# Gated and relational graph layers, each followed by top-two expert routing

A Trainium2 kernel in raw Bass, and a series of changes to it. Each change is traced through the code, then its result is given.

The kernel runs a gated graph layer and a relational graph layer over tokens held in `X`, and follows each with a feed-forward block in which every token goes to two of eight experts. `label_rows` appends an id and a share to each row of `ROWS`, and `send_rows` scatters the rows into `slots` in DRAM, whose other rows keep a copy of `EMPTY`. In `experts` the sync queue loads blocks of 512 rows into six buffers, the tensor, scalar and vector engines compute them through three-deep rings, and the GpSimd queue scatters `ys` by id into `results`. `fetch` reads `results` back in token order, and `mix` adds both choices to `X`. Counting semaphores such as `y_sb`, `y_stored` and `labelled` order the queues.

## The inputs

The reference program's inputs, by name, type and shape:

~~~text
x: float32 [128, 64, 128]
adj: int32 [128, 64, 64]
nodemask: float32 [128, 64]
L0_gnn_weight: float32 [3, 128, 128]
L0_gnn_w_ih: float32 [384, 128]
L0_gnn_w_hh: float32 [384, 128]
L0_gnn_b_ih: float32 [384]
L0_gnn_b_hh: float32 [384]
L0_ffn_Wg: float32 [8, 128]
L0_ffn_bg: float32 [8]
L0_ffn_W1: float32 [8, 512, 128]
L0_ffn_b1: float32 [8, 512]
L0_ffn_W2: float32 [8, 128, 512]
L0_ffn_b2: float32 [8, 128]
L1_gnn_W_fwd: float32 [128, 128]
L1_gnn_W_bwd: float32 [128, 128]
L1_gnn_W_loop: float32 [128, 128]
L1_gnn_Wg_fwd: float32 [128, 128]
L1_gnn_Wg_bwd: float32 [128, 128]
L1_gnn_Wg_loop: float32 [128, 128]
L1_gnn_b_fwd: float32 [39, 128]
L1_gnn_b_bwd: float32 [39, 128]
L1_gnn_b_loop: float32 [1, 128]
L1_gnn_bg_fwd: float32 [39, 128]
L1_gnn_bg_bwd: float32 [39, 128]
L1_gnn_bg_loop: float32 [1, 128]
L1_ffn_Wr: float32 [128, 8]
L1_ffn_br: float32 [8]
L1_ffn_ln_g: float32 [8, 128]
L1_ffn_ln_b: float32 [8, 128]
L1_ffn_W1: float32 [8, 128, 512]
L1_ffn_b1: float32 [8, 512]
L1_ffn_W2: float32 [8, 512, 128]
L1_ffn_b2: float32 [8, 128]
~~~

## The kernel

This version passes the check below. Parts that the changes do not touch are left out, as marked.

~~~python
from contextlib import ExitStack
import concourse.bass as bass
from concourse import mybir
F32 = mybir.dt.float32
F16 = mybir.dt.float16
I32 = mybir.dt.int32
ALU = mybir.AluOpType
ACT = mybir.ActivationFunctionType
AX_X = mybir.AxisListType.X
P = 128
NODES = 64
E = 8
HID = 512
CH = HID // P
LAYERS = 3
QUAD = 4
GT = 4
GW = GT * P
BLK = 512
RING = 3
XRING = 6
ROW = 2 * P + 4
RELS = 39
AS = 16.0
WS = 64.0
PS = AS * WS
EPS = 1e-5
BIG = 3.0e38
def flat(ap):
    return ap.rearrange("p a b -> p (a b)")
def wait_from(eng, sem, value):
    if not isinstance(value, int) or value > 0:
        eng.wait_ge(sem, value)
# ... lines 34 to 37 left out
def program(nc, ins, out):
    TOK = ins["x"].shape[0] * NODES
    NT = TOK // P
    NG = NT // GT
    NBLK = 2 * TOK // BLK + E - 1
    NBLK += -NBLK % RING
    x_v = ins["x"].rearrange("(t g) n d -> (g n) t d", g=2)
    out_v = out.rearrange("(t g) n d -> (g n) t d", g=2)
    adj_v = ins["adj"].rearrange("(t g) s n -> (g s) t n", g=2)
    with ExitStack() as ctx:
        def sb(name, shape, dt, c=ctx):
            return c.enter_context(nc.sbuf_tensor(name, shape, dt))
        slots = [nc.dram_tensor(f"slots{m}", [NBLK * BLK, ROW // 2], I32).ap() for m in range(2)]
        kept = [nc.dram_tensor(f"kept{m}", [P, 2 * E * HID], F16).ap() for m in range(2)]
        results = [nc.dram_tensor(f"results{m}", [2 * TOK, P], F32).ap() for m in range(2)]
        X = sb("X", [P, NT, P], F32)
        ADJ = sb("ADJ", [P, NT, NODES], I32)
        MASK = sb("MASK", [P, NT, P], F16)
        W1 = sb("W1", [P, 2, E * HID], F16)
        W2 = sb("W2", [P, 2, E * CH * P], F16)
        EMPTY = W1[:, 0, 0:GT * ROW].rearrange("p (r c) -> p r c", r=GT)
        ROWS32 = sb("ROWS", [P, NT, ROW // 2], I32)
        ROWS = ROWS32[:, :, :].bitcast(F16)
        ident = sb("ident", [P, P], F16)
        identf = sb("identf", [P, P], F32)
        before = sb("before", [P, P], F16)
        ones = sb("ones", [P, P], F16)
        ones16 = sb("ones16", [1, P], F16)
        hold = sb("hold", [P, 1], F32)
        mhalf = sb("mhalf", [P, GT], F32)
        revidx = sb("revidx", [P, E], F32)
        WHH = sb("WHH", [P, 2, 3 * P], F16)
        WIH = sb("WIH", [P, LAYERS, 2, 3 * P], F16)
        dest = WIH[:, 1, 0, 0:2 * NT].bitcast(I32)
        WREL = sb("WREL", [P, 3, 2, 2 * P], F16)
        WGATE = sb("WGATE", [P, 2, 2, E], F16)
        VT = sb("VT", [P, 96], F32)
# ... lines 75 to 78 left out
        S = sb("S", [P, NT, E], F32)
        prob = sb("prob", [P, 2, NT], F32)
        pos = sb("pos", [P, 2, NT], I32)
        owner = sb("owner", [P, NBLK], I32)
        general = sb("general", [P, 1], I32)
        C_B1A, C_B1B, C_LNG, C_LNB, C_IH, C_HH, C_WG = 0, 32, 64, 72, 80, 83, 86
        NV = C_WG + E
        banks = [ctx.enter_context(nc.psum_tensor(f"bank{i}", [P, 512], F32)) for i in range(8)]
        dma_sems = [ctx.enter_context(nc.semaphore(f"indexed{i}")) for i in range(8)]
        zeroed = ctx.enter_context(nc.semaphore("slots_zeroed"))
# ... lines 89 to 108 left out
        def _(pool):
            first = used[0]
            for a, b in zip(used, used[1:] + [None]):
                if b != a + 1:
                    pool.sem_clear(range(first, a + 1))
                    first = b
def setup(nc, ins, k):
    X, ADJ, MASK = k["X"], k["ADJ"], k["MASK"]
    banks, VT, NT, NBLK = k["banks"], k["VT"], k["NT"], k["NBLK"]
    ident, identf = k["ident"], k["identf"]
    with ExitStack() as ctx:
        def sb(name, shape, dt):
            return ctx.enter_context(nc.sbuf_tensor(name, shape, dt))
        def sem(name):
            return ctx.enter_context(nc.semaphore(name))
        V = sb("V", [P, P], F32)
        SM = sb("SM", [P, 15, P], F32)
        ST = sb("ST", [P, 12, P], F32)
# ... lines 127 to 140 left out
        EMPTY = k["EMPTY"]
# ... lines 142 to 169 left out
        NSMALL = nsmall[0]
        @block.gpsimd
        def _(pool):
            pool.memset(EMPTY[:, :, :], 0.0).then_inc(pchain, 1)
            pool.memset(ident[:, :], 0.0).then_inc(pchain, 1)
            pool.memset(identf[:, :], 0.0).then_inc(pchain, 1)
# ... lines 176 to 191 left out
        def _(act):
            act.dma_start(ADJ[:, :, :], k["adj_v"]).then_inc(adj_loaded, 16)
        @block.tensor
        def _(pe):
            pe.wait_ge(consts, 4)
            pe.wait_ge(loaded, NSMALL)
            pe.wait_ge(vchain, 1)
            pe.transpose(banks[0][:, 0:k["NV"]], V[0:k["NV"], :], identf[0:k["NV"], 0:k["NV"]]).then_inc(small_ps, 1)
            for n, src in enumerate([0, 1, 2, 3, 4, 5, 6, 7, 8, 12, 13, 14]):
                pe.transpose(banks[1 + n // 4][:, n % 4 * P:(n % 4 + 1) * P], SM[:, src, :],
                             identf[:, :]).then_inc(small_ps, 1)
            pe.wait_ge(small_sb, 4)
            for l in range(LAYERS):
                pe.matmul(banks[l][:, 0:3 * P], ST[:, 6 + l, :], flat(ST[:, 0:3, :]),
                          start=True, stop=True).then_inc(small_ps, 1)
            pe.wait_ge(small_sb, 7)
            for n in range(3):
                pe.matmul(banks[n][:, 0:P], SM[:, 9 + n, :], ST[:, 9 + n, :], start=True, stop=True)
                pe.transpose(banks[n][:, P:2 * P], SM[:, 9 + n, :], identf[:, :]).then_inc(small_ps, 1)
# ... lines 211 to 263 left out
def part_norm(dve, k, x_of, st, mv, sems, n):
# ... lines 265 to 274 left out
    dve.wait_ge(aggr_done, n)
    dve.tensor_scalar(mv[:, :, 1], mv[:, :, 1], EPS, None, ALU.add).then_inc(var_done, 1)
def root(pool, k, mv, rstd, sems, n):
    pool.wait_ge(sems[2], n)
# ... lines 279 to 301 left out
def first_norm(nc, k):
    X, ROWS, NG = k["X"], k["ROWS"], k["NG"]
    with ExitStack() as ctx:
        def sb(name, shape):
            return [ctx.enter_context(nc.sbuf_tensor(f"n_{name}{p}", shape, F32)) for p in range(2)]
        norm, st, mv, rstd = sb("norm", [P, GT, P]), sb("st", [P, GT, 6]), sb("mv", [P, GT, 2]), sb("rstd", [P, GT])
        lns = [ctx.enter_context(nc.semaphore("n_" + n)) for n in ("stats", "aggr", "var", "rstd", "norm")]
        hi, lo = (ctx.enter_context(nc.semaphore("n_" + n)) for n in ("hi", "lo"))
        block = ctx.enter_context(nc.Block())
        @block.vector
        def _(dve):
            def stats(g, p):
                part_norm(dve, k, lambda q: tile_of(X, GT * g + q), st[p], mv[p], lns, g + 1)
            def norms(g, p):
                wait_from(dve, hi, g - 1)
                finish_norm(dve, lambda q: tile_of(X, GT * g + q), lambda q: norm[p][:, q, :], mv[p], rstd[p], lns, g + 1)
            def los(g, p):
                dve.wait_ge(hi, g + 1)
                rows = tiles_of(ROWS, GT * g, GT)
                lo_part(dve, rows[:, :, P:2 * P], norm[p][:, :, :], rows[:, :, 0:P]).then_inc(lo, 1)
            staggered(dve, NG, 2, [(0, stats), (2, los), (1, norms)])
        @block.scalar
        def _(act):
            def his(g, p):
                act.wait_ge(lns[4], g + 1)
                act.activation(tiles_of(ROWS, GT * g, GT)[:, :, 0:P], norm[p][:, :, :], ACT.Copy, scale=AS).then_inc(hi, 1)
            staggered(act, NG, 2, [(0, his)])
        @block.gpsimd
        def _(pool):
            staggered(pool, NG, 2, [(0, lambda g, p: root(pool, k, mv[p], rstd[p], lns, g + 1))])
def gated_graph(nc, k):
    X, MASK, ROWS, WHH, WIH = k["X"], k["MASK"], k["ROWS"], k["WHH"], k["WIH"]
    ident, gru_b, banks = k["ident"], k["gru_b"], k["banks"]
    QUADS = k["NG"] // QUAD
    PER = LAYERS * QUAD
    with ExitStack() as ctx:
        def sb(name, shape, dt):
            return ctx.enter_context(nc.sbuf_tensor(name, shape, dt))
        def sem(name):
            return ctx.enter_context(nc.semaphore("a_" + name))
# ... lines 342 to 344 left out
        H = [sb(f"a_H{p}", [P, GW], F32) for p in four]
        two = range(2)
        agg = [sb(f"a_agg{j}", [P, 2, GW], F16) for j in two]
        R = [sb(f"a_R{j}", [P, GW], F32) for j in two]
        Z = [sb(f"a_Z{j}", [P, GW], F32) for j in two]
        Y = [sb(f"a_Y{j}", [P, GW], F32) for j in two]
        N = [sb(f"a_N{j}", [P, GW], F32) for j in two]
        T = [sb(f"a_T{j}", [P, GW], F32) for j in two]
        XH = [sb(f"a_XH{j}", [P, GW], F32) for j in two]
# ... lines 354 to 360 left out
        AG, TR = banks[0:2], banks[2:4]
        BR, BZ, BH, BN = banks[4:8]
# ... lines 363 to 366 left out
                for s in range(PER):
                    step(PER * it + s, it, s // QUAD, s % QUAD)
            turns(eng, QUADS, quad)
        def has(m):
            return not isinstance(m, int) or m >= 0
        LAST = PER * QUADS
        block = ctx.enter_context(nc.Block())
        @block.sync
        def _(sp):
            for slots in k["slots"]:
                rows = slots.rearrange("(n p r) c -> n p (r c)", p=P, r=GT)
                for n in range(k["NBLK"]):
                    sp.dma_start(rows[n], flat(k["EMPTY"][:, :, :]).bitcast(I32)).then_inc(k["zeroed"], 16)
        @block.tensor
        def _(pe):
            def h_parts(n, p):
                wait_from(pe, r_sb, n)
                passes(pe, BR[:, :], lambda s: WHH[:, s, 0:P], lambda s: hT[p][:, s, :], True, False)
                wait_from(pe, t1, n)
                passes(pe, BH[:, :], lambda s: WHH[:, s, 2 * P:], lambda s: hT[p][:, s, :], True, True)
                wait_from(pe, y_sb, n)
                passes(pe, BZ[:, :], lambda s: WHH[:, s, P:2 * P], lambda s: hT[p][:, s, :], True, False)
            def agg_parts(n, l, j):
                pe.wait_ge(agg_lo, n + 1)
                passes(pe, BR[:, :], lambda s: WIH[:, l, s, 0:P], lambda s: agg[j][:, s, :], False, True)\
                    .then_inc(r_ps, 1)
                wait_from(pe, t2, n)
                passes(pe, BN[:, :], lambda s: WIH[:, l, s, 2 * P:], lambda s: agg[j][:, s, :], True, True)\
                    .then_inc(n_ps, 1)
                passes(pe, BZ[:, :], lambda s: WIH[:, l, s, P:2 * P], lambda s: agg[j][:, s, :], False, True)\
                    .then_inc(z_ps, 1)
            def aggregate(it, l, p):
                for q in range(GT):
                    t = GT * (QUAD * it + p) + q
                    for s in range(2):
                        h = tok[p][:, s, q, :] if l else tile_of(ROWS, t)[:, s * P:(s + 1) * P]
                        i = pe.matmul(AG[p % 2][:, q * P:(q + 1) * P], h, tile_of(MASK, t),
                                      start=(q == 0 and s == 0), stop=(s == 1), skip_group_check=True)
# ... lines 405 to 410 left out
            def start(g, p):
                for q in range(GT):
                    for s in range(2):
                        i = pe.matmul(TR[p % 2][:, q * P:(q + 1) * P], tile_of(ROWS, GT * g + q)[:, s * P:(s + 1) * P],
                                      ident[:, :], start=(q == 0 and s == 0), stop=(s == 1), skip_group_check=True)
                i.then_inc(start_ps, 1)
# ... lines 417 to 449 left out
        def _(act):
# ... lines 451 to 468 left out
            def new(n, j):
                act.wait_ge(t2, n + 1)
                act.activation(N[j][:, :], T[j][:, :], ACT.Tanh, bias=gru_b[:, 2:3], scale=1 / PS).then_inc(n_sb, 1)
            def hi(n, p):
                act.wait_ge(h_new, n + 1)
# ... lines 474 to 494 left out
        def _(dve):
            def end(g, p):
                xg = flat(tiles_of(X, GT * g, GT))
                dve.wait_ge(end_ps, g + 1)
                dve.scalar_tensor_tensor(out=XH[p % 2][:, :], in0=AGh[p % 2][:, 0, :], scalar=1 / AS, in1=xg,
                                         op0=ALU.mult, op1=ALU.add).then_inc(x_half, 1)
                dve.wait_ge(x_half, g + 1)
                dve.scalar_tensor_tensor(out=xg, in0=AGh[p % 2][:, 1, :], scalar=1 / AS, in1=XH[p % 2][:, :],
                                         op0=ALU.mult, op1=ALU.add).then_inc(x_new, 1)
            def begin(g, p):
                dve.wait_ge(start_hi, g + 1)
                dve.tensor_tensor(hT[p][:, 1, :], H[p][:, :], hT[p][:, 0, :], ALU.subtract).then_inc(start_lo, 1)
            def inner(n, j):
                dve.wait_ge(r_sb, n + 1)
                dve.scalar_tensor_tensor(out=T[j][:, :], in0=BH[:, :], scalar=gru_b[:, 3:4], in1=R[j][:, :],
                                         op0=ALU.add, op1=ALU.mult).then_inc(t1, 1)
                dve.wait_ge(n_ps, n + 1)
                dve.wait_ge(t1, n + 1)
                dve.tensor_tensor(T[j][:, :], T[j][:, :], BN[:, :], ALU.add).then_inc(t2, 1)
            def state(n, j, p):
                dve.wait_ge(n_sb, n + 1)
                dve.wait_ge(y_sb, n + 1)
                dve.scalar_tensor_tensor(out=T[j][:, :], in0=N[j][:, :], scalar=AS, in1=Y[j][:, :],
                                         op0=ALU.mult, op1=ALU.mult).then_inc(u_sb, 1)
                dve.wait_ge(zh_sb, n + 1)
                dve.wait_ge(u_sb, n + 1)
# ... lines 521 to 547 left out
        def _(pool):
            def step(m, it, l, p):
                if l == 0:
                    pool.wait_ge(start_H, QUAD * it + p + 1)
                pool.wait_ge(z_sb, m + 1)
                pool.tensor_tensor(Z[p % 2][:, :], Z[p % 2][:, :], H[p][:, :], ALU.mult).then_inc(zh_sb, 1)
            quads(pool, step)
def router(nc, k):
    X, ROWS, S, WGATE, NG, ident, banks = k["X"], k["ROWS"], k["S"], k["WGATE"], k["NG"], k["ident"], k["banks"]
    with ExitStack() as ctx:
        def sb(name, shape, dt=F32):
            return [ctx.enter_context(nc.sbuf_tensor(f"s_{name}{p}", shape, dt)) for p in range(2)]
        def sem(name):
            return ctx.enter_context(nc.semaphore("s_" + name))
# ... lines 562 to 565 left out
        TB, SC = banks[0:4], banks[4:6]
        block = ctx.enter_context(nc.Block())
        @block.vector
        def _(dve):
            def stats(g, p):
                part_norm(dve, k, lambda q: tile_of(X, GT * g + q), st[p], mv[p], lns, g + 1)
            def norms(g, p):
                wait_from(dve, hi, g - 1)
                finish_norm(dve, lambda q: tile_of(X, GT * g + q), lambda q: norm[p][:, q, :], mv[p], rstd[p], lns, g + 1)
            def los(g, p):
                dve.wait_ge(hi, g + 1)
                rows = tiles_of(ROWS, GT * g, GT)
                lo_part(dve, rows[:, :, P:2 * P], norm[p][:, :, :], rows[:, :, 0:P]).then_inc(lo, 1)
            def scores(g, p):
                dve.wait_ge(s_ps, g + 1)
                dve.tensor_tensor(tiles_of(S, GT * g, GT), SC[p][:, 0:GT * E].rearrange("p (q e) -> p q e", e=E),
                                  k["gate_b"][:, 0:1, :].to_broadcast([P, GT, E]), ALU.add).then_inc(score, 1)
            staggered(dve, NG, 2, [(0, stats), (2, los), (4, scores), (1, norms)])
        @block.scalar
        def _(act):
            def his(g, p):
                act.wait_ge(lns[4], g + 1)
                act.activation(tiles_of(ROWS, GT * g, GT)[:, :, 0:P], norm[p][:, :, :], ACT.Copy, scale=AS).then_inc(hi, 1)
            def turned(g, p):
                act.wait_ge(t_ps, g + 1)
                wait_from(act, s_ps, g - 1)
                for s in range(2):
                    act.activation(xT[p][:, s, :], TB[2 * p + s][:, :], ACT.Copy).then_inc(hi_T, 1)
            staggered(act, NG, 2, [(2, turned), (0, his)])
        @block.tensor
        def _(pe):
            def turn(g, p):
                pe.wait_ge(lo, g + 1)
                wait_from(pe, hi_T, 2 * (g - 1))
                for s in range(2):
                    for q in range(GT):
                        i = pe.matmul(TB[2 * p + s][:, q * P:(q + 1) * P],
                                      tile_of(ROWS, GT * g + q)[:, s * P:(s + 1) * P], ident[:, :],
                                      start=(q == 0), stop=True, skip_group_check=True)
                i.then_inc(t_ps, 1)
            def scores(g, p):
                pe.wait_ge(hi_T, 2 * (g + 1))
                wait_from(pe, score, g - 1)
                for q in range(GT):
                    i = passes(pe, SC[p][:, q * E:(q + 1) * E], lambda s: xT[p][:, s, q * P:(q + 1) * P],
                               lambda s: WGATE[:, 0, s, :], q == 0, True)
                i.then_inc(s_ps, 1)
            staggered(pe, NG, 2, [(0, turn), (1, scores)])
        @block.gpsimd
        def _(pool):
            staggered(pool, NG, 2, [(0, lambda g, p: root(pool, k, mv[p], rstd[p], lns, g + 1))])
def route(nc, k, tag):
    S, prob, pos, owner, revidx, banks = k["S"], k["prob"], k["pos"], k["owner"], k["revidx"], k["banks"]
    NT, NBLK = k["NT"], k["NBLK"]
    with ExitStack() as ctx:
        def sb(name, shape, dt):
            return ctx.enter_context(nc.sbuf_tensor("r" + tag + name, shape, dt))
        def sem(name):
            return ctx.enter_context(nc.semaphore("r" + tag + name))
# ... lines 625 to 640 left out
        MAXB = NT * P // BLK
        block = ctx.enter_context(nc.Block())
        @block.gpsimd
        def _(pool):
            pool.iota(steps[:, :], pattern=[[1, 2 * NBLK]], base=0, channel_multiplier=0,
                      allow_small_or_imprecise_dtypes=True).then_inc(iota_done, 1)
            pool.iota(k["dest"], pattern=[[P, NT]], base=0, channel_multiplier=1)
        @block.vector
        def _(dve):
# ... lines 650 to 691 left out
            link(dve.tensor_tensor(ends[:, :, :],
                                   steps[:, 0:NBLK].rearrange("p (m o) -> p m o", o=1).to_broadcast([P, NBLK, E]),
                                   nblk[c][:, :].rearrange("p (o e) -> p o e", o=1).to_broadcast([P, NBLK, E]), ALU.is_ge))
            link(dve.tensor_reduce(who_b[:, :], ends[:, :, :], AX_X, ALU.add))
            dve.tensor_scalar(owner[:, :], who_b[:, :], float(E - 1), None, ALU.min)
            link(dve.tensor_tensor(nown[:, :], nblk[c][:, :], nown[:, :], ALU.subtract))
            link(dve.tensor_scalar(nown[:, :], nown[:, :], float(BLK), None, ALU.mult))
            link(dve.tensor_tensor(pre[a][:, :, :], pre[a][:, :, :], counts[:, :, :], ALU.subtract))
            link(dve.tensor_tensor(pre[a][:, :, :], pre[a][:, :, :], by_e(nown[:, :]), ALU.add))
            link(dve.tensor_tensor(pre[a][:, :, :], pre[a][:, :, :],
                                   banks[0][:, 0:NT * E].rearrange("p (t e) -> p t e", e=E), ALU.add))
            for n in range(2):
                link(dve.tensor_tensor(tmp[:, :, :], hot[n][:, :, :], pre[a][:, :, :], ALU.mult))
                link(dve.tensor_reduce(posf[:, n, :], tmp[:, :, :], AX_X, ALU.add))
            dve.tensor_copy(flat(pos[:, :, :]), flat(posf[:, :, :]))
        @block.tensor
        def _(pe):
            pe.wait_ge(picked, 1)
            pe.matmul(banks[0][:, 0:NT * E], k["before"][:, :], flat(both[:, :, :]), start=True, stop=True)\
                .then_inc(ranked, 1)
            pe.matmul(banks[1][:, 0:NT * E], k["ones"][:, :], flat(both[:, :, :]), start=True, stop=True)\
                .then_inc(ranked, 1)
        @block.scalar
        def _(act):
            act.wait_ge(picked, 2)
            act.activation(prob[:, 0, :], gap[:, :], ACT.Sigmoid, scale=1 / PS)
            act.activation(prob[:, 1, :], gap[:, :], ACT.Sigmoid, scale=-1 / PS)
def label_rows(dve, k, c, h, labelled):
    NT = k["NT"]
    part = slice(h * NT // 2, (h + 1) * NT // 2)
    ids = k["ROWS32"][:, part, P:P + 1]
    shares = k["ROWS32"][:, part, P + 1:P + 2].bitcast(F32)
    one = lambda a: a.rearrange("p (t o) -> p t o", o=1)
    dve.tensor_scalar(ids, one(k["dest"][:, part]), c * NT * P, None, ALU.add)
    dve.tensor_copy(shares, one(k["prob"][:, c, part])).then_inc(labelled, 1)
def label_all(dve, k, labelled, sent):
    for h in range(2):
        label_rows(dve, k, 0, h, labelled)
    for h in range(2):
        dve.wait_ge(sent[h], 16 * (k["NT"] // 2))
        label_rows(dve, k, 1, h, labelled)
def send_rows(pool, k, slots, labelled, sent):
    H = k["NT"] // 2
    for c in range(2):
        for h in range(2):
            pool.wait_ge(labelled, 2 * c + h + 1)
            for t in range(h * H, (h + 1) * H):
                pool.indirect_dma_start(
                    out=slots, out_offset=bass.IndirectOffsetOnAxis(ap=k["pos"][:, c, t:t + 1], axis=0),
                    in_=k["ROWS32"][:, t, :], in_offset=None).then_inc(sent[h], 16)
    for h in range(2):
        pool.wait_ge(sent[h], 32 * H)
def scatter_reload(nc, k, sent):
    with ExitStack() as ctx:
        back = ctx.enter_context(nc.semaphore("weights_back"))
        labelled = ctx.enter_context(nc.semaphore("labelled2"))
        block = ctx.enter_context(nc.Block())
        @block.gpsimd
        def _(pool):
            send_rows(pool, k, k["slots"][1], labelled, sent)
        @block.vector
        def _(dve):
            label_all(dve, k, labelled, sent)
        @block.sync
        def _(sp):
            for n, w in enumerate((k["W1"], k["W2"])):
                sp.dma_start(w[:, :, :].rearrange("p s n -> p (s n)"), k["kept"][n]).then_inc(back, 16)
            sp.wait_ge(back, 32)
def scatter_weights(nc, ins, k, sent):
    W1, W2, VT, MASK, ADJ, banks, ident, NT = (k[n] for n in ("W1", "W2", "VT", "MASK", "ADJ", "banks", "ident", "NT"))
    with ExitStack() as ctx:
        def sb(name, shape, dt):
            return ctx.enter_context(nc.sbuf_tensor("w_" + name, shape, dt))
        def sem(name):
            return ctx.enter_context(nc.semaphore("w_" + name))
        N = E * HID
        stage = [sb(f"stage{m}", [P, N], F32) for m in range(2)]
        SPL = sb("SPL", [P, 2, N], F16)
        G = SPL[:, :, :].rearrange("p s n -> p (s n)").bitcast(F32)
        H = N // 2
        OUT = sb("OUT", [P, 2, H], F16)
# ... lines 773 to 784 left out
        def _(pool):
            pool.memset(onesf, 1.0).then_inc(ones_set, 1)
            pool.wait_ge(k["zeroed"], 2 * k["NBLK"] * 16)
            send_rows(pool, k, k["slots"][0], labelled, sent)
        @block.sync
        def _(sp):
            sp.dma_start(stage[0][:, :].rearrange("p (n d) -> p n d", d=P),
                         ins["L0_ffn_W1"].rearrange("e (c p) d -> p (e c) d", p=P)).then_inc(loaded[0], 16)
            sp.dma_start(stage[1][:, :].rearrange("p (e h) -> p e h", e=E),
                         ins["L0_ffn_W2"].rearrange("e d h -> d e h")).then_inc(loaded[1], 16)
            sp.wait_ge(lo, 1)
            sp.dma_start(stage[0][:, :].rearrange("p (e h) -> p e h", e=E),
                         ins["L1_ffn_W1"].rearrange("e d h -> d e h")).then_inc(loaded[0], 16)
            sp.wait_ge(lo, 2)
            sp.dma_start(stage[1][:, :].rearrange("p (n d) -> p n d", d=P),
                         ins["L1_ffn_W2"].rearrange("e (c p) d -> p (e c) d", p=P)).then_inc(loaded[1], 16)
            for c in range(4):
                sp.wait_ge(lo2, c + 1)
                sp.dma_start(k["kept"][c // 2].rearrange("p (s n) -> p s n", s=2)[:, :, c % 2 * H:(c % 2 + 1) * H],
                             OUT[:, :, :]).then_inc(stored, 16)
            sp.wait_ge(stored, 64)
        @block.scalar
        def _(act):
            for m, W in enumerate((W1, W2)):
                act.wait_ge(loaded[m], 16)
                if m:
                    act.wait_ge(t_ps, 16)
                act.activation(SPL[:, 0, :], stage[m][:, :], ACT.Copy, scale=WS).then_inc(hi, 1)
                for b in range(16 * m, 16 * m + 16):
                    act.wait_ge(t_ps, b + 1)
                    act.activation(W[:, b // 8 % 2, (b % 8) * 512:(b % 8 + 1) * 512],
                                   banks[4 + b % 4][:, 0:256].bitcast(F16), ACT.Copy).then_inc(t_sb, 1)
            act.wait_ge(gained, 1)
            act.wait_ge(counted, 1)
            for c in range(4):
                if c == 2:
                    act.wait_ge(loaded[1], 32)
                if c:
                    act.wait_ge(stored, 16 * c)
                act.activation(OUT[:, 0, :], half_of(c), ACT.Copy, scale=WS).then_inc(hi2, 1)
# ... lines 825 to 845 left out
        def _(dve):
            def part(out, src, first):
                return dve.scalar_tensor_tensor(out=out, in0=src, scalar=WS, in1=first, op0=ALU.mult, op1=ALU.subtract)
            for h in range(2):
                label_rows(dve, k, 0, h, labelled)
            for n, step in enumerate((
                    lambda: dve.tensor_scalar(few, flat(ADJ[:, :, :]), 1, RELS + 2, ALU.max, ALU.min),
                    lambda: dve.tensor_scalar(few, few, 21.0, None, ALU.subtract),
                    lambda: dve.tensor_tensor(few, few, few, ALU.mult),
                    lambda: dve.tensor_scalar(few, few, 400.0, None, ALU.is_lt))):
                step().then_inc(chain, 1)
                dve.wait_ge(chain, n + 1)
            dve.tensor_reduce(cnt[:, :], few, AX_X, ALU.add).then_inc(counted, 1)
            for m in range(2):
                dve.wait_ge(hi, m + 1)
                part(SPL[:, 1, :], stage[m][:, :], SPL[:, 0, :]).then_inc(lo, 1)
            for h in range(2):
                half = slice(h * NODES, (h + 1) * NODES)
                dve.tensor_scalar(MASK[half, :, half], ADJ[half, :, :], 1, None, ALU.is_equal)
            dve.wait_ge(t_ps, 32)
            dve.wait_ge(loaded[0], 32)
            for e in range(E):
                i = dve.tensor_scalar(G[:, e * HID:(e + 1) * HID], stage[0][:, e * HID:(e + 1) * HID],
                                      VT[:, k["C_LNG"] + e:k["C_LNG"] + e + 1], None, ALU.mult)
            i.then_inc(gained, 1)
            for c in range(4):
                dve.wait_ge(hi2, c + 1)
                part(OUT[:, 1, :], half_of(c), OUT[:, 0, :]).then_inc(lo2, 1)
            dve.wait_ge(b_ps, 1)
            dve.tensor_tensor(VT[:, k["C_B1B"]:k["C_B1B"] + E * CH], VT[:, k["C_B1B"]:k["C_B1B"] + E * CH],
                              banks[0][:, 0:E * CH], ALU.add).then_inc(b_new, 1)
            dve.wait_ge(total, 1)
            dve.tensor_copy(k["general"][:, :], banks[1][:, 0:1])
            for h in range(2):
                dve.wait_ge(sent[h], 16 * (NT // 2))
                label_rows(dve, k, 1, h, labelled)
def experts(nc, k, tag, func, b1_col, m):
    W1, W2, VT, b2rows, owner, banks, ident = (k[n] for n in ("W1", "W2", "VT", "b2rows", "owner", "banks", "ident"))
    NBLK = k["NBLK"]
    x_rows = k["slots"][m].rearrange("(b p r) c -> p b (r c)", p=P, r=BLK // P)
    with ExitStack() as ctx:
        def sb(name, shape, dt):
            return ctx.enter_context(nc.sbuf_tensor("e" + tag + name, shape, dt))
        def sem(name):
            return ctx.enter_context(nc.semaphore("e" + tag + name))
        ring = range(RING)
        six = range(XRING)
        xr = [k["ROWS32"][:, GT * j:GT * (j + 1), :] for j in six]
        xs = [k["ROWS"][:, GT * j:GT * (j + 1), :] for j in six]
        xT = [sb(f"xT{j}", [P, 2, BLK], F16) for j in ring]
        hf = [sb(f"hf{c}", [P, BLK], F32) for c in range(CH)]
        hs = [sb(f"hs{j}", [P, 2, CH, BLK], F16) for j in ring]
        ys = [sb(f"ys{j}", [P, BLK], F32) for j in ring]
        x_loaded = [sem(f"x_loaded{j}") for j in six]
        y_stored = [sem(f"y_stored{j}") for j in ring]
        xT_ps, xT_sb, h_ps, h_f32, h_hi, h_lo, y_ps, y_sb = (
            sem(n) for n in ("xT_ps", "xT_sb", "h_ps", "h_f32", "h_hi", "h_lo", "y_ps", "y_sb"))
        HB, TB, YB = banks[0:4], banks[4], banks[5:8]
        TBh = TB[:, :].bitcast(F16).rearrange("p (s n) -> p s n", s=2)
        def rounds(eng, step):
            whole = NBLK // XRING - 1
            for j in six:
                step(j, j, 0)
            with eng.Fori(1, whole) as i:
                for j in six:
                    step(XRING * i + j, j, i)
            for b in range(whole * XRING, NBLK):
                step(b, b % XRING, b // XRING)
        def uses(j, i):
            return XRING // RING * i + j // RING
        last = lambda b: isinstance(b, int) and b == NBLK - 1
        block = ctx.enter_context(nc.Block())
        @block.sync
        def _(sp):
            def load(b, j):
                sp.dma_start(flat(xr[j]),
                             flat(x_rows[:, bass.ds(b, 1), :])).then_inc(x_loaded[j], 16)
            for j in six:
                load(j, j)
            def step(b, j, i):
                if not (isinstance(b, int) and b + XRING >= NBLK):
                    sp.wait_ge(y_stored[j % RING], 16 * GT * (uses(j, i) + 1))
                    load(b + XRING, j)
            rounds(sp, step)
        @block.gpsimd
        def _(pool):
            for b in range(NBLK):
                pool.wait_ge(y_sb, b + 1)
                for q in range(GT):
                    pool.indirect_dma_start(
                        out=k["results"][m],
                        out_offset=bass.IndirectOffsetOnAxis(ap=xr[b % XRING][:, q, P:P + 1], axis=0),
                        in_=ys[b % RING][:, q * P:(q + 1) * P], in_offset=None, bounds_check=2 * k["NT"] * P - 1,
                        oob_is_err=False).then_inc(y_stored[b % RING], 16)
            for j in ring:
                pool.wait_ge(y_stored[j], 16 * GT * (NBLK // RING))
        @block.tensor
        def _(pe):
            def turn_over(b, j, i):
                pe.wait_ge(x_loaded[j], 16 * (i + 1))
                wait_from(pe, xT_sb, b)
                for s in range(2):
                    for q in range(GT):
                        t = pe.transpose(TBh[:, s, q * P:(q + 1) * P], xs[j][:, q, s * P:(s + 1) * P], ident[:, :])
                t.then_inc(xT_ps, 1)
            def up(b, j, e):
                pe.wait_ge(xT_sb, b + 1)
                for c in range(CH):
                    wait_from(pe, h_f32, 4 * b + c - 3)
                    passes(pe, HB[c][:, :], lambda s: W1[:, s, bass.ds(e * HID + c * P, P)],
                           lambda s: xT[j % RING][:, s, :], True, True).then_inc(h_ps, 1)
            def down(b, j, e):
                wait_from(pe, y_sb, b - RING + 1)
                for q in range(GT):
                    o = YB[j % RING][:, q * P:(q + 1) * P]
                    for s in range(2):
                        pe.matmul(o, k["ones16"][:, :], b2rows[:, m, s, bass.ds(e * P, P)],
                                  start=(q == 0 and s == 0), stop=False, skip_group_check=True)
                pe.wait_ge(h_lo, 4 * b + 4)
                for q in range(GT):
                    o = YB[j % RING][:, q * P:(q + 1) * P]
                    for c in range(CH):
                        t = passes(pe, o, lambda s: hs[j % RING][:, s, c, q * P:(q + 1) * P],
                                   lambda s: W2[:, s, bass.ds(e * HID + c * P, P)], False, c == CH - 1)
                t.then_inc(y_ps, 1)
            def who(b):
                return pe.value_load(owner[0:1, bass.ds(b, 1)], min_val=0, max_val=E - 1)
            turn_over(0, 0, 0)
            up(0, 0, who(0))
# ... lines 975 to 983 left out
        def _(act):
            def step(b, j, i):
                e = act.value_load(owner[0:1, bass.ds(b, 1)], min_val=0, max_val=E - 1)
                wait_from(act, y_ps, b - RING + 1)
                def hidden(c):
                    act.wait_ge(h_ps, 4 * b + c + 1)
                    wait_from(act, h_lo, 4 * b + c - 3)
                    act.activation(hf[c][:, :], HB[c][:, :], func, bias=VT[:, bass.ds(e * CH + b1_col + c, 1)],
                                   scale=1 / PS).then_inc(h_f32, 1)
                def hi(c):
                    act.wait_ge(h_f32, 4 * b + c + 1)
                    act.activation(hs[j % RING][:, 0, c, :], hf[c][:, :], ACT.Copy, scale=AS).then_inc(h_hi, 1)
                hidden(0)
                for c in range(1, CH):
                    hidden(c)
                    hi(c - 1)
                hi(CH - 1)
            rounds(act, step)
        @block.vector
        def _(dve):
            def turned(b, j):
                dve.wait_ge(xT_ps, b + 1)
                wait_from(dve, h_ps, 4 * (b - RING + 1))
                dve.tensor_copy(flat(xT[j % RING][:, :, :]), flat(TBh)).then_inc(xT_sb, 1)
            def lo(b, j, c):
                dve.wait_ge(h_hi, 4 * b + c + 1)
                dve.scalar_tensor_tensor(out=hs[j % RING][:, 1, c, :], in0=hf[c][:, :], scalar=AS, in1=hs[j % RING][:, 0, c, :],
                                         op0=ALU.mult, op1=ALU.subtract).then_inc(h_lo, 1)
            turned(0, 0)
            for c in range(CH):
                if c == 2:
                    turned(1, 1)
                lo(0, 0, c)
            def step(b, j, i):
                for c in range(CH):
                    if c == 2 and not (isinstance(b, int) and b >= NBLK - 2):
                        turned(b + 2, (j + 2) % XRING)
                    if not last(b):
                        lo(b + 1, (j + 1) % XRING, c)
                dve.wait_ge(y_ps, b + 1)
                wait_from(dve, y_stored[j % RING], 16 * GT * uses(j, i))
                for q in range(GT):
                    t = dve.tensor_scalar(ys[j % RING][:, q * P:(q + 1) * P], YB[j % RING][:, q * P:(q + 1) * P],
                                          xr[j][:, q, P + 1:P + 2].bitcast(F32), 1 / PS, ALU.mult, ALU.mult)
                t.then_inc(y_sb, 1)
            rounds(dve, step)
def mix(dve, k, G, t0, sem_half, sem_full, n):
    xg = flat(tiles_of(k["X"], t0, GT))
    for c, done in ((0, sem_half), (1, sem_full)):
        dve.tensor_tensor(xg, xg, flat(G[:, c, :, :]), ALU.add).then_inc(done, 1)
        dve.wait_ge(done, n)
def fetch(sp, k, m, g, G, sem):
    rows = k["results"][m].rearrange("(c t p) d -> p c t d", c=2, p=P)
    for c in range(2):
        sp.dma_start(G[:, c, :, :], rows[:, c, bass.ds(GT * g, GT), :]).then_inc(sem, 16)
def relational(nc, ins, k):
    X, MASK, ADJ, ROWS, WREL, WGATE, S = (k[n] for n in ("X", "MASK", "ADJ", "ROWS", "WREL", "WGATE", "S"))
    ident, banks, NG, NT = k["ident"], k["banks"], k["NG"], k["NT"]
    with ExitStack() as ctx:
        def sb(name, shape, dt):
            return ctx.enter_context(nc.sbuf_tensor("c_" + name, shape, dt))
        def sem(name):
            return ctx.enter_context(nc.semaphore("c_" + name))
        two = range(2)
        G = [sb(f"G{p}", [P, 2, GT, P], F32) for p in two]
# ... lines 1049 to 1059 left out
        AC, AT = sb("AC", [P, GT, P], F16), sb("AT", [P, GT, P], F16)
        HG = sb("HG", [P, GT, 2, 2, P], F32)
        BB = sb("BB", [P, 2, 2, P], F32)
        SUM = sb("SUM", [P, 2, 2, P], F32)
        SIG = sb("SIG", [P, 2, P], F32)
        VG = SIG
        VS = sb("VS", [P, 2, 2, P], F16)
        HOT = sb("HOT", [P, 2, P], F16)
        RV = sb("RV", [P, RELS], F32)
        relrows = nc.dram_tensor("relrows", [RELS, 4 * P], F32).ap()
# ... lines 1070 to 1091 left out
        def _(pool):
            for r in range(RELS):
                i = pool.memset(RV[:, r:r + 1], float(r + 2))
            i.then_inc(rv_set, 1)
            for s in range(NG + 2):
                if s < NG:
                    root(pool, k, mv[0][s % 2], rstd[0][s % 2], ln_a, s + 1)
                if s >= 2:
                    root(pool, k, mv[1][s % 2], rstd[1][s % 2], ln_b, s - 1)
                    root(pool, k, mv[2][s % 2], rstd[2][s % 2], ln_c, s - 1)
        @block.sync
        def _(sp):
            for n, name in enumerate(("b_fwd", "bg_fwd", "b_bwd", "bg_bwd")):
                sp.dma_start(relrows[:, n * P:(n + 1) * P], ins["L1_gnn_" + name]).then_inc(rows_packed, 16)
            for g in two:
                fetch(sp, k, 0, g, G[g], gathered[g])
            sp.wait_ge(rows_packed, 64)
            for g in range(NG):
                with if_general(sp):
                    def rel(r):
                        wait_from(sp, g_used, (g * RELS + r) * GT)
                        sp.dma_start(BB[:, :, :, :].rearrange("p a b c -> p (a b c)"),
                                     relrows[bass.ds(r, 1), :].to_broadcast([P, 4 * P])).then_inc(g_bias, 16)
                    turns(sp, RELS, rel)
                if g + 2 < NG:
                    sp.wait_ge(full, g + 1)
                    fetch(sp, k, 0, g + 2, G[g % 2], gathered[g % 2])
# ... lines 1119 to 1230 left out
        def _(dve):
# ... lines 1232 to 1257 left out
            def general(g, p):
                with if_general(dve):
# ... lines 1260 to 1269 left out
                    for q in range(GT):
                        dve.wait_ge(g_hg_ps, GT * g + q + 1)
                        dve.tensor_scalar(HG[:, q, :, :, :].rearrange("p a b c -> p (a b c)"), GB[:, :], 1 / PS, None,
                                          ALU.mult).then_inc(g_hg, 1)
                    dve.wait_ge(g_hg, GT * g + GT)
                    dve.wait_ge(rv_set, 1)
                    def rel(r):
                        dve.wait_ge(g_bias, 16 * (g * RELS + r + 1))
                        for q in range(GT):
# ... lines 1279 to 1283 left out
                            dve.scalar_tensor_tensor(out=VG[:, :, :], in0=SUM[:, :, 0, :], scalar=WS, in1=SIG[:, :, :],
                                                     op0=ALU.mult, op1=ALU.mult).then_inc(g_val, 1)
                            wait_from(dve, g_used, m)
                            dve.tensor_scalar(HOT[:, 0, :], AT[:, q, :], RV[:, bass.ds(r, 1)], None, ALU.is_equal)
# ... lines 1288 to 1306 left out
            def los_c(g, p):
                dve.wait_ge(hi_c, g + 1)
                rows = tiles_of(ROWS, GT * g, GT)
                lo_part(dve, rows[:, :, P:2 * P], norm_c[p][:, :, :], rows[:, :, 0:P]).then_inc(lo_c, 1)
            def scores(g, p):
                dve.wait_ge(score_ps, g + 1)
# ... lines 1313 to 1316 left out
def combine(nc, k):
    NG, X = k["NG"], k["X"]
    RG = 4
    with ExitStack() as ctx:
        def sem(name):
            return ctx.enter_context(nc.semaphore("d_" + name))
        G = [ctx.enter_context(nc.sbuf_tensor(f"d_G{p}", [P, 2, GT, P], F32)) for p in range(RG)]
# ... lines 1324 to 1327 left out
        def _(sp):
            for g in range(NG):
                if g >= RG:
                    sp.wait_ge(full, g - RG + 1)
                fetch(sp, k, 1, g, G[g % RG], fetched[g % RG])
        @block.vector
        def _(dve):
            def four(it):
                for p in range(RG):
                    g = RG * it + p
                    dve.wait_ge(fetched[p], 32 * (it + 1))
                    mix(dve, k, G[p], GT * g, half, full, g + 1)
            turns(dve, NG // RG, four)
        @block.scalar
        def _(act):
            def group(g):
                act.wait_ge(full, g + 1)
                act.dma_start(k["out_v"][:, bass.ds(GT * g, GT), :], tiles_of(X, GT * g, GT)).then_inc(stored, 16)
            turns(act, NG, group)
            act.wait_ge(stored, 16 * NG)
_UNUSED = ("nodemask",)
def kernel(**inputs):
# ... lines 1350 to 1355 left out
    for name in inputs:
# ... lines 1357 to 1360 left out
        args[name] = nc.dram_tensor(f"in_{name}_dram", a.shape, _mybir.dt.from_np(a.dtype), kind="ExternalInput").ap()
    shape = inputs["x"].shape
    out = nc.dram_tensor("out_dram", shape, _mybir.dt.from_np(_np.dtype("float32")), kind="ExternalOutput").ap()
# ... lines 1364 to 1367 left out
~~~

## The check

Each version is built for the chip and then run in the instruction-level simulator with its race detector on. The run must end, and the outputs must be finite and agree with the reference within bounds. A version can fail by a data race (a PSUM bank conflict among them), a semaphore race, a deadlock, NaN or inf, wrong values, a read of memory that it has not written, or a refusal by the build. The simulator fills memory that was never written with NaN and refuses most reads of bytes that still belong to an earlier tile.

## Change 1, to the kernel above

This one passes the check and is taken as given; later changes start from it.

~~~diff
--- before.py
+++ after.py
@@ -1033,7 +1033,7 @@
         dve.tensor_tensor(xg, xg, flat(G[:, c, :, :]), ALU.add).then_inc(done, 1)
         dve.wait_ge(done, n)
 def fetch(sp, k, m, g, G, sem):
-    rows = k["results"][m].rearrange("(c t p) d -> p c t d", c=2, p=P)
+    rows = k["results"][m][0:2 * k["NT"] * P, :].rearrange("(c t p) d -> p c t d", c=2, p=P)
     for c in range(2):
         sp.dma_start(G[:, c, :, :], rows[:, c, bass.ds(GT * g, GT), :]).then_inc(sem, 16)
 def relational(nc, ins, k):
~~~

## Change 2, on top of change 1

~~~diff
--- before.py
+++ after.py
@@ -47,17 +47,16 @@
     with ExitStack() as ctx:
         def sb(name, shape, dt, c=ctx):
             return c.enter_context(nc.sbuf_tensor(name, shape, dt))
-        slots = [nc.dram_tensor(f"slots{m}", [NBLK * BLK, ROW // 2], I32).ap() for m in range(2)]
+        slots = [nc.dram_tensor(f"slots{m}", [NBLK * BLK, ROW], F16).ap() for m in range(2)]
         kept = [nc.dram_tensor(f"kept{m}", [P, 2 * E * HID], F16).ap() for m in range(2)]
-        results = [nc.dram_tensor(f"results{m}", [2 * TOK, P], F32).ap() for m in range(2)]
+        results = [nc.dram_tensor(f"results{m}", [2 * TOK + BLK, P], F32).ap() for m in range(2)]
         X = sb("X", [P, NT, P], F32)
         ADJ = sb("ADJ", [P, NT, NODES], I32)
         MASK = sb("MASK", [P, NT, P], F16)
         W1 = sb("W1", [P, 2, E * HID], F16)
         W2 = sb("W2", [P, 2, E * CH * P], F16)
         EMPTY = W1[:, 0, 0:GT * ROW].rearrange("p (r c) -> p r c", r=GT)
-        ROWS32 = sb("ROWS", [P, NT, ROW // 2], I32)
-        ROWS = ROWS32[:, :, :].bitcast(F16)
+        ROWS = sb("ROWS", [P, NT, ROW], F16)
         ident = sb("ident", [P, P], F16)
         identf = sb("identf", [P, P], F32)
         before = sb("before", [P, P], F16)
@@ -376,7 +375,7 @@
             for slots in k["slots"]:
                 rows = slots.rearrange("(n p r) c -> n p (r c)", p=P, r=GT)
                 for n in range(k["NBLK"]):
-                    sp.dma_start(rows[n], flat(k["EMPTY"][:, :, :]).bitcast(I32)).then_inc(k["zeroed"], 16)
+                    sp.dma_start(rows[n], flat(k["EMPTY"][:, :, :])).then_inc(k["zeroed"], 16)
         @block.tensor
         def _(pe):
             def h_parts(n, p):
@@ -719,8 +718,8 @@
 def label_rows(dve, k, c, h, labelled):
     NT = k["NT"]
     part = slice(h * NT // 2, (h + 1) * NT // 2)
-    ids = k["ROWS32"][:, part, P:P + 1]
-    shares = k["ROWS32"][:, part, P + 1:P + 2].bitcast(F32)
+    ids = k["ROWS"][:, part, 2 * P:2 * P + 2].bitcast(I32)
+    shares = k["ROWS"][:, part, 2 * P + 2:2 * P + 4].bitcast(F32)
     one = lambda a: a.rearrange("p (t o) -> p t o", o=1)
     dve.tensor_scalar(ids, one(k["dest"][:, part]), c * NT * P, None, ALU.add)
     dve.tensor_copy(shares, one(k["prob"][:, c, part])).then_inc(labelled, 1)
@@ -738,7 +737,7 @@
             for t in range(h * H, (h + 1) * H):
                 pool.indirect_dma_start(
                     out=slots, out_offset=bass.IndirectOffsetOnAxis(ap=k["pos"][:, c, t:t + 1], axis=0),
-                    in_=k["ROWS32"][:, t, :], in_offset=None).then_inc(sent[h], 16)
+                    in_=k["ROWS"][:, t, :], in_offset=None).then_inc(sent[h], 16)
     for h in range(2):
         pool.wait_ge(sent[h], 32 * H)
 def scatter_reload(nc, k, sent):
@@ -890,7 +889,6 @@
             return ctx.enter_context(nc.semaphore("e" + tag + name))
         ring = range(RING)
         six = range(XRING)
-        xr = [k["ROWS32"][:, GT * j:GT * (j + 1), :] for j in six]
         xs = [k["ROWS"][:, GT * j:GT * (j + 1), :] for j in six]
         xT = [sb(f"xT{j}", [P, 2, BLK], F16) for j in ring]
         hf = [sb(f"hf{c}", [P, BLK], F32) for c in range(CH)]
@@ -918,7 +916,7 @@
         @block.sync
         def _(sp):
             def load(b, j):
-                sp.dma_start(flat(xr[j]),
+                sp.dma_start(xs[j][:, :, :].rearrange("p r c -> p (r c)"),
                              flat(x_rows[:, bass.ds(b, 1), :])).then_inc(x_loaded[j], 16)
             for j in six:
                 load(j, j)
@@ -929,14 +927,14 @@
             rounds(sp, step)
         @block.gpsimd
         def _(pool):
-            for b in range(NBLK):
+            def step(b, j, i):
                 pool.wait_ge(y_sb, b + 1)
                 for q in range(GT):
                     pool.indirect_dma_start(
                         out=k["results"][m],
-                        out_offset=bass.IndirectOffsetOnAxis(ap=xr[b % XRING][:, q, P:P + 1], axis=0),
-                        in_=ys[b % RING][:, q * P:(q + 1) * P], in_offset=None, bounds_check=2 * k["NT"] * P - 1,
-                        oob_is_err=False).then_inc(y_stored[b % RING], 16)
+                        out_offset=bass.IndirectOffsetOnAxis(ap=xs[j][:, q, 2 * P:2 * P + 2].bitcast(I32), axis=0),
+                        in_=ys[j % RING][:, q * P:(q + 1) * P], in_offset=None).then_inc(y_stored[j % RING], 16)
+            rounds(pool, step)
             for j in ring:
                 pool.wait_ge(y_stored[j], 16 * GT * (NBLK // RING))
         @block.tensor
@@ -1024,7 +1022,7 @@
                 wait_from(dve, y_stored[j % RING], 16 * GT * uses(j, i))
                 for q in range(GT):
                     t = dve.tensor_scalar(ys[j % RING][:, q * P:(q + 1) * P], YB[j % RING][:, q * P:(q + 1) * P],
-                                          xr[j][:, q, P + 1:P + 2].bitcast(F32), 1 / PS, ALU.mult, ALU.mult)
+                                          xs[j][:, q, 2 * P + 2:2 * P + 4].bitcast(F32), 1 / PS, ALU.mult, ALU.mult)
                 t.then_inc(y_sb, 1)
             rounds(dve, step)
 def mix(dve, k, G, t0, sem_half, sem_full, n):
~~~

The change types `slots` and `ROWS` as F16, reads ids and shares through bitcasts, adds `BLK` rows to `results`, drops the scatter's bounds check and issues the scatter under `rounds`. Two things are to be checked: whether every id in a loaded row, rows left from `EMPTY` included, names a proper row of `results`, and whether `y_sb` and `y_stored` order each looped scatter against reuse of `ys` and `xs`.

`label_rows` gives tokens the ids 0 to `2 * NT * P - 1`, while unfilled rows keep the id of `EMPTY`, one per position (p, r) in all blocks. A scatter waits for `y_sb` at `b + 1`. The vector engine rewrites `ys` after `16 * GT * uses(j, i)`, and the sync queue reloads `xs[j]` after `16 * GT * (uses(j, i) + 1)`. That reuse is ordered.

The break comes earlier, in `send_rows`. It now reads `ROWS[:, t, :]` as 260 F16 elements, and columns 258 and 259 are the two halves of an F32 share. The low half is 16 mantissa bits of a sigmoid, and 2,046 of the 65,536 patterns, one in 32, are F16 NaN. A tile holds 128 shares, four such on average, so the typed read of `ROWS` meets NaN. As I32 no pattern is one.

A chip would copy these bytes intact: the Trainium skill's "DMA: Bandwidth & Descriptors" has a cast only where dtypes differ or the destination is float32r. Without `bounds_check`, unfilled rows of nearby blocks also write one `results` row unordered, but `experts` needs the sent slots first.

Verdict: it produces NaN or inf.

Result: the version produced NaN or inf.

~~~text
NonfiniteError: ROWS has 6 nan elements, 0.018028846153846156%
~~~

## Change 3, on top of change 1

~~~diff
--- before.py
+++ after.py
@@ -1024,7 +1024,7 @@
                 wait_from(dve, y_stored[j % RING], 16 * GT * uses(j, i))
                 for q in range(GT):
                     t = dve.tensor_scalar(ys[j % RING][:, q * P:(q + 1) * P], YB[j % RING][:, q * P:(q + 1) * P],
-                                          xr[j][:, q, P + 1:P + 2].bitcast(F32), 1 / PS, ALU.mult, ALU.mult)
+                                          xs[j][:, q, 2 * P + 2:2 * P + 4].bitcast(F32), 1 / PS, ALU.mult, ALU.mult)
                 t.then_inc(y_sb, 1)
             rounds(dve, step)
 def mix(dve, k, G, t0, sem_half, sem_full, n):
~~~

The change reads the share that scales `ys` from two F16 columns of `xs[j]` bitcast to F32, in place of one column of `xr[j]`. Two things are to be checked: whether `2 * P + 2:2 * P + 4` of `ROWS` covers exactly the bytes of column `P + 1` of `ROWS32`, and whether the bitcast of that slice gives an aligned F32 scalar of one element per partition.

`ROWS32` has rows of `ROW // 2` = 130 words, and `ROWS` is its F16 bitcast with 260 columns; both have a row of 520 bytes. Column `P + 1` = 129 of the words covers bytes 516 to 519. Columns 258 and 259 of F16 start at 2 × 258 = 516 and also end at 519. `xs[j]` and `xr[j]` take the same rows `GT * j` to `GT * j + 3`, so `q` picks the same one. The bytes are the share's.

Two F16 columns bitcast to F32 leave one element, so the operand is [128, 1]. It starts at a multiple of 520 plus 516 inside a tensor allocated as I32, and both numbers divide by 4, which is the start alignment that the Trainium skill's "SBUF — State Buffer" asks of fp32.

Before this read the vector engine has passed `turned(b, j)`, whose `xT_ps` wait follows the `x_loaded[j]` wait in `turn_over`. The reload of the buffer waits for `y_stored`, which follows `y_sb`. The scalar is loaded and stable.

Verdict: it passes the check.

Result: the version passed the check.

## Change 4, on top of change 1

~~~diff
--- before.py
+++ after.py
@@ -49,7 +49,7 @@
             return c.enter_context(nc.sbuf_tensor(name, shape, dt))
         slots = [nc.dram_tensor(f"slots{m}", [NBLK * BLK, ROW // 2], I32).ap() for m in range(2)]
         kept = [nc.dram_tensor(f"kept{m}", [P, 2 * E * HID], F16).ap() for m in range(2)]
-        results = [nc.dram_tensor(f"results{m}", [2 * TOK, P], F32).ap() for m in range(2)]
+        results = [nc.dram_tensor(f"results{m}", [2 * TOK + BLK, P], F32).ap() for m in range(2)]
         X = sb("X", [P, NT, P], F32)
         ADJ = sb("ADJ", [P, NT, NODES], I32)
         MASK = sb("MASK", [P, NT, P], F16)
~~~

The change allocates `results` with `BLK` more rows, while the scatter keeps its bounds check and `fetch` keeps its row slice. Two things are to be checked: whether the slice in `fetch` makes the `(c t p)` split independent of the added rows, and whether `bounds_check=2 * k["NT"] * P - 1` admits the same ids into the enlarged tensor as into the smaller one.

`fetch` takes rows 0 to `2 * k["NT"] * P - 1` and only then splits them with `c=2` and `p=P`. The length of `t` is `2 * NT * P / 256 = NT`, whatever follows the slice, and `c` equal to 1 starts at row `NT * P`. `label_rows` adds `c * NT * P` to `dest`, which runs over `t * P + p`, so second choices start at that row too. For the last group the tiles end at `NT - 1`, which is row `2 * NT * P - 1`. The split is independent of the 512 added rows, and none of them is read.

The scatter's `bounds_check` is `2 * k["NT"] * P - 1`, computed from `NT` and not from the tensor. An id from a token lies at or below it and is written at the same row, since a row is still `P` floats wide. An id above it is dropped by `oob_is_err=False`, although the tensor now has 512 rows beyond that bound. The admitted ids are the same set, and each of the `2 * NT * P` token ids occurs once, so every fetched row has been written.

Verdict: it passes the check.

Result: the version passed the check.
